# A change to a kernel

A Trainium2 kernel in raw Bass. Each change is traced through the code before it is run; then its result is given, and at the end why.

## The inputs

From the reference program:

~~~python
kernel_name = 'mk_conv_preact_d1_conv_nchw256_20b66c'
_drawn_inputs = setup_inputs
def setup_inputs(seed: int = 0):
    np.random.seed(seed)
    _w = jnp.asarray
    def _rec_inputs():
        import jax
        import jax.numpy as jnp
        _gk = jax.random.key(seed)
        x = -2.928e-05 + 0.1 * jax.random.normal(jax.random.fold_in(_gk, 1), (4, 256, 64, 64), jnp.float32)
        return x
    x = _rec_inputs()
    def _L0_conv_setup():
        import jax, jax.numpy as jnp
        import numpy as np
        B, C, H, W = (4, 256, 64, 64)
        CI = C // 2
        EPS = 1e-05
        key = jax.random.key(seed)
        ks = jax.random.split(key, 3)
        return {'x': jax.random.normal(ks[0], (B, C, H, W), dtype=jnp.float32) * 0.1, 'g_w': jax.random.normal(ks[1], (CI, C), dtype=jnp.float32) * 0.05, 'g_b': jnp.zeros((CI,), dtype=jnp.float32), 'W_w': jax.random.normal(ks[2], (C, CI), dtype=jnp.float32) * 0.05, 'W_b': jnp.zeros((C,), dtype=jnp.float32), 'gamma': jnp.ones((C,), dtype=jnp.float32), 'beta': jnp.zeros((C,), dtype=jnp.float32)}
    _L0_conv_all = _L0_conv_setup()
    _L0_conv_in = {k: v for k, v in _L0_conv_all.items() if k in ('g_w', 'g_b', 'W_w', 'W_b', 'gamma', 'beta', )}
    del _L0_conv_all
    return {
        "x": x,
        "L0_conv_g_w": _L0_conv_in["g_w"],
        "L0_conv_g_b": _L0_conv_in["g_b"],
        "L0_conv_W_w": _L0_conv_in["W_w"],
        "L0_conv_W_b": _L0_conv_in["W_b"],
        "L0_conv_gamma": _L0_conv_in["gamma"],
        "L0_conv_beta": _L0_conv_in["beta"],
    }
def setup_inputs(seed=0):
    import zlib
    import numpy as np
    out = dict(_drawn_inputs(seed))
    spreads = {'L0_conv_g_b': (0.0, 0.1),
     'L0_conv_W_b': (0.0, 0.1),
     'L0_conv_gamma': (1.0, 0.2),
     'L0_conv_beta': (0.0, 0.1)}
    factors = {}
    for name, (base, spread) in spreads.items():
        noise = np.random.default_rng([zlib.crc32(name.encode()), seed]).standard_normal(out[name].shape)
        drawn = base * np.exp(spread * noise) if base else spread * noise
        out[name] = jnp.asarray(drawn.astype(out[name].dtype))
    for name, factor in factors.items():
        out[name] = (out[name] * factor).astype(out[name].dtype)
    return out
~~~

## The kernel

This version passes the check below. Parts that the changes do not touch are left out, as marked.

~~~python
from contextlib import ExitStack
import concourse.bass as bass
from concourse import mybir
F32 = mybir.dt.float32
F32R = mybir.dt.float32r
ALU = mybir.AluOpType
ACT = mybir.ActivationFunctionType
AX = mybir.AxisListType
P = 128
B, C, N = 4, 256, 4096
CI = 128
K = C // P
W = 512
NB = N // W
T = W // P
TPB = NB * T
TILES = NB * TPB
# ... lines 18 to 20 left out
SLOTS = 8
LBUFS = 5
HIS, LOS = 3, 2
LAG = 2
# ... lines 25 to 28 left out
CHUNKS = [(j, c) for j in range(NB) for c in range(j, NB)]
CHUNK_NO = {jc: u for u, jc in enumerate(CHUNKS)}
SLOT = [0, 1, 2, 3, 4, 5, 6, 7,
# ... lines 32 to 38 left out
BEFORE = {u: max((v for v in range(u) if SLOT[v] == SLOT[u]), default=None) for u in range(len(CHUNKS))}
# ... lines 40 to 44 left out
def plan_tiles(j):
    first = j + 1 if turned_self(j, j) else j
# ... lines 47 to 54 left out
    left = [(0.06 + 0.84 * (q + 0.5) / nl, q // T, q % T) for q in range(nl)]
    if first > j:
        left += [((0.13 if j == 1 else 0.07) + 0.035 * q, j, q) for q in range(T)]
    return [(c, r) for _, c, r in sorted(right + left)]
ORDER = [plan_tiles(j) for j in range(NB)]
def tile(p):
    j, i = divmod(p, TPB)
    c, r = ORDER[j][i]
    return j, c, r, c < j or turned_self(j, c)
LEFT = [p for p in range(TILES) if tile(p)[3]]
NLEFT = len(LEFT)
RIGHT = [p for p in range(TILES) if not tile(p)[3]]
# ... lines 67 to 79 stand in the diff
    return j * TPB + ORDER[j].index((c, T - 1))
def plan_products():
    at = {}
    for j in range(1, NB):
        n = T * (NB - j)
        steps = range((j - 1) * TPB, (j - 1) * TPB + 25)
        where = [s for s in steps if not tile(s)[3]]
        more = [s for s in steps if tile(s)[3]]
# ... lines 88 to 91 left out
        for q in range(n):
            c, t = j + q // T, q % T
            u = CHUNK_NO[j, c]
            step = where[q * len(where) // n]
            if BEFORE[u] is not None:
                step = max(step, last_use(BEFORE[u]) + 1 + (t // 2 if j == 1 else t))
# ... lines 98 to 108 left out
def plan_exps():
    at = {}
    for j, c in CHUNKS:
# ... lines 112 to 114 left out
        for t in range(T):
            step = j * TPB + ORDER[j].index((c, 0)) - 7 + t
# ... lines 117 to 120 left out
EXPS_AT = {s: [x for x in PRODUCTS if EXP_STEP.get(x) == s] for s in range(FIRST_EXP, TILES)}
EXP_NO = {x: n for n, x in enumerate(x for s in range(FIRST_EXP, TILES) for x in EXPS_AT[s])}
NEXP = len(EXP_NO)
LAST_EXP = {j: max(EXP_NO[x] for x in EXP_NO if x[0] == j) for j in range(NB)}
SPILLS = {k: [u for u, (j, c) in enumerate(CHUNKS) if c > j and SLOT[u] == k] for k in range(SLOTS)}
LAST_IN_SLOT = {k: max(u for u in range(len(CHUNKS)) if SLOT[u] == k) for k in range(SLOTS)}
X_AT = (NB - 2) * TPB
STATS_AT = X_AT + 8
GROUP_AT = STATS_AT + NB
XN_AT = GROUP_AT + 4
# ... lines 131 to 140 stand in the diff
            buf.append(None)
# ... lines 142 to 170 stand in the diff
FQ = 4
FW = N // FQ
PIECES = [(b, q) for b in range(B) for q in range(FQ)]
FIN_AT = {X_AT + 2 + 3 * q: (True, 2, q) for q in range(FQ)}
LAST_PRODUCT = max(max(PRODUCT_STEP.values()), SLOT_USE[0], SLOT_USE[1])
FIN_ORDER = [(True, q // FQ, q % FQ) for q in range(2 * FQ)] + [(False, q // FQ, q % FQ) for q in range(2 * FQ)]
FIN_AT |= {LAST_PRODUCT + 2 + 5 * n // 2: piece for n, piece in enumerate(FIN_ORDER)}
assert min(s for s, piece in FIN_AT.items() if piece[:2] == (False, 1)) > max(SLOT_USE[2], SLOT_USE[3]) + 1
assert max(FIN_AT) < TILES
# ... lines 180 to 186 left out
        if more and s in NEXT_G_AT:
# ... lines 188 to 199 left out
def nonlocal_block(nc, x, wg, bg, ww, vec, out):
# ... lines 201 to 204 left out
    with ExitStack() as ctx:
        def sb(name, shape, dt=F32):
            return ctx.enter_context(nc.sbuf_tensor(name, shape, dt))
        def psum(name, shape):
            return ctx.enter_context(nc.psum_tensor(name, shape, F32))
        def sem(name):
            return ctx.enter_context(nc.semaphore(name))
        with ExitStack() as scope:
# ... lines 213 to 216 left out
            gh = scoped("gh", [P, NB, T, CI])
            gl = scoped("gl", [P, NB, T, CI])
        fx_a = sb("fx_a", [P, K, N])
        fx_b = sb("fx_b", [P, K, N])
        fy_c = sb("fy_c", [P, N])
        fy_d = sb("fy_d", [P, N])
        ring = sb("ring", [P, SLOTS, T, W])
        xraw = ring[:, SLOTS // 2:, :, :].rearrange("p s t w -> p (s t w)").rearrange("p (k n) -> p k n", k=K)
        fx = [fx_a, fx_b, xraw, fx_a]
        fy = [ring[:, 0:2, :, :].rearrange("p s t w -> p (s t w)"),
              ring[:, 2:4, :, :].rearrange("p s t w -> p (s t w)"),
# ... lines 228 to 233 stand in the diff
        lacc = sb("lacc", [P, W])
        maxrow = sb("maxrow", [P, W])
        yn = sb("yn", [P, W])
# ... lines 237 to 243 stand in the diff
        bgb = sb("bgb", [P, CI])
        vecs = sb("vecs", [P, 3, K])
        bst = sb("bst", [P, K, NB, 6])
        mv = sb("mv", [P, K, 2])
        gst = sb("gst", [P, 4, K])
        neghalf = sb("neghalf", [P, K])
        gnp = sb("gnp", [P, B, 2, K])
        rowm = sb("rowm", [P, T, NB])
        mx = sb("mx", [P, 2, T])
# ... lines 253 to 265 left out
        lps = bank[:, 6, :]
        sps = bank[:, 7, :]
# ... lines 268 to 285 left out
        gh_made = sem("gh_made")
        gl_made = sem("gl_made")
# ... lines 288 to 290 left out
        max_own = sem("max_own")
        max_made = sem("max_made")
# ... lines 293 to 299 stand in the diff
        turned = sem("turned")
        hi_made = sem("hi_made")
        lo_made = sem("lo_made")
# ... lines 303 to 309 stand in the diff
        inverse_spread = sem("inverse_spread")
        inverse_taken = sem("inverse_taken")
# ... lines 312 to 319 left out
        fin_x = [sem(f"fin_x{b}") for b in range(B - 1)]
        fin_x_last = [sem(f"fin_x_last{q}") for q in range(FQ)]
        fin_y = [sem(f"fin_y{b}") for b in range(B)]
# ... lines 323 to 328 left out
        def spill_count(n, u):
            mine = SPILLS[SLOT[u]]
            return n * (16 * len(mine)) + 16 * (mine.index(u) + 1)
        def left_at(w):
            j, c, row, _ = tile(LEFT[w])
# ... lines 334 to 340 stand in the diff
        def _(sp):
            def load_x(n, q):
                k, cut = divmod(q, X_CUTS)
                cols = slice(cut * (N // X_CUTS), (cut + 1) * (N // X_CUTS))
                sp.dma_start(xraw[:, k, cols], xd[bass.ds(n, 1), :, k, cols].rearrange("b p n -> p (b n)")
                             ).then_inc(x_in[q], 16)
            def send(n, u):
                sp.wait_ge(f_taken, n * NPROD + PRODUCT_NO[(*CHUNKS[u], T - 1)] + 1)
                sp.dma_start(spill[pair(*CHUNKS[u])], ring[:, SLOT[u], :, :]).then_inc(spilled[SLOT[u]], 16)
# ... lines 350 to 363 stand in the diff
                sp.dma_start(yd[bass.ds(b, 1), :, j * W:(j + 1) * W].rearrange("b p w -> p (b w)"), yn[:, :]
                             ).then_inc(y_stored, 16)
            def load_final(is_x, b, q):
                cols = slice(q * FW, (q + 1) * FW)
                if is_x:
                    sp.dma_start(fx[b][:, :, cols], xd[b, :, :, cols]
                                 ).then_inc(fin_x[b] if b < B - 1 else fin_x_last[q], 16)
                else:
# ... lines 372 to 378 stand in the diff
                    if LOAD_STEP[w] == s:
                        load_left(b, w)
                for u in SPILLS_AT.get(s, []):
                    send(b, u)
                if more and s - 1 in NEXT_PRODUCTS:
# ... lines 384 to 386 left out
                j, i = divmod(s, TPB)
                if j >= 1 and i == SCALE_AT + LATE[j - 1] + 1:
                    store_y(b, j - 1)
                if tail and s == SCALE_AT + LATE[NB - 1] + 1:
                    store_y(b - 1, NB - 1)
                if not more and s in FIN_AT:
                    is_x, n, q = FIN_AT[s]
                    if q == 0:
# ... lines 395 to 400 stand in the diff
                            sp.wait_ge(y_stored, (B - 1) * (16 * NB))
                    load_final(is_x, n, q)
            for q in range(K * X_CUTS):
                load_x(0, q)
            sp.dma_start(wraw, wg.rearrange("(k p) c -> p k c", p=P)).then_inc(consts_in, 16)
            sp.dma_start(wwt[:, :], ww).then_inc(consts_in, 16)
            sp.dma_start(bgb[:, :], bg.partition_broadcast(P)).then_inc(consts_in, 16)
            sp.dma_start(vecs[:, :, :], vec).then_inc(consts_in, 16)
            for u in SPILLS_AT[-1]:
                send(0, u)
            for s in range(HEAD):
                step(0, s, True)
            with sp.Fori(0, B - 1) as b:
                for s in range(HEAD, TILES):
                    step(b, s, True)
                for s in range(HEAD):
                    step(b + 1, s, True, tail=True)
            for s in range(HEAD, TILES):
# ... lines 419 to 424 stand in the diff
            for q in range(FQ):
                load_final(False, 3, q)
            for f, (b, q) in enumerate(PIECES):
                cols = slice(q * FW, (q + 1) * FW)
                sp.wait_ge(fin_added, f + 1)
                sp.dma_start(outd[b, :, :, cols], fx[b][:, :, cols]
                             ).then_inc(fin_out if b > 0 else fin_out_first[q], 16)
                if b == 1:
                    sp.wait_ge(fin_out_first[q], 16)
                    load_final(True, B - 1, q)
            sp.wait_ge(fin_out, 16 * (B - 1) * FQ)
        @block.gpsimd
        def _(pool):
# ... lines 438 to 440 left out
            def make_xl(n, c):
                cols = slice(c * W, (c + 1) * W)
                pool.wait_ge(xh_made, n * NB + c + 1)
                nc.gpsimd.tensor_tensor(xl[:, :, cols], xraw[:, :, cols], xh[:, :, cols].bitcast(F32),
# ... lines 445 to 452 stand in the diff
                for w in range(NLEFT):
                    if more and w == AHEAD[GROUP_AT + 2]:
                        rstd(b + 1)
                    for c in range(NB):
                        if more and w == AHEAD[XN_AT + c]:
                            make_xl(b + 1, c)
                    for s, c in NEXT_G_AT.items():
                        if more and w == AHEAD[s]:
                            make_gl(b + 1, c)
                    j = tile(LEFT[w])[0]
                    if w == LEFT_OF[j][0]:
                        pool.wait_ge(maxrow_made, b * (NB - 1) + j)
                    if LEFT_BUF[w] is not None:
                        mine = LOADS[LEFT_BUF[w]]
                        pool.wait_ge(loaded[LEFT_BUF[w]], b * (16 * len(mine)) + 16 * (mine.index(w) + 1))
                    nc.gpsimd.tensor_tensor(left_at(w), left_at(w), maxrow[:, :],
# ... lines 469 to 475 stand in the diff
            nc.gpsimd.affine_select(out=ident[:, :], in_=ident[:, :], compare_op=ALU.not_equal, fill=1.0, base=0,
                                    pattern=[[-1, P]], channel_multiplier=1)
# ... lines 478 to 489 left out
            with pool.Fori(0, B - 1) as b:
                image(b, True)
            image(B - 1, False)
# ... lines 493 to 495 left out
        def _(act):
            def make_xh(n, c):
# ... lines 498 to 507 stand in the diff
                    act.wait_ge(max_made, b * NB + j + 1)
                    if c > j:
                        act.wait_ge(spilled[SLOT[u]], spill_count(b, u))
                nc.scalar.activation(ring[:, SLOT[u], t, :], ring[:, SLOT[u], t, :], ACT.Exp,
                                     bias=nmax[:, j % 2, t:t + 1], accum_out=rsum[:, j % 2, t, c:c + 1]
                                     ).then_inc(right_exp, 1)
            def take_maxrow(b, j):
                act.wait_ge(rows_made, b * (NB - 1) + j)
                if j > 1:
                    act.wait_ge(left_sub, b * NLEFT + LEFT_OF[j][0])
                nc.scalar.copy(maxrow[:, :], sps).then_inc(maxrow_made, 1)
# ... lines 519 to 538 stand in the diff
                    act.wait_ge(wy_made, b * (K * NB) + K * j)
                    act.wait_ge(y_stored, b * (16 * NB) + 16 * j)
# ... lines 541 to 548 stand in the diff
                    act.wait_ge(wy_made, b * (K * NB))
# ... lines 550 to 562 stand in the diff
                if more and s - TILES in EXPS_AT:
# ... lines 564 to 574 stand in the diff
                    make_xh(b + 1, s - XN_AT)
            act.wait_ge(consts_in, 16 * 4)
            nc.scalar.copy(wgh[:, :, :], wraw).then_inc(wg_hi, 1)
            for c in range(NB):
                make_xh(0, c)
            for c in NEXT_G_AT.values():
                make_gh(0, c, first=True)
            for s in range(FIRST_EXP, 0):
                for x3 in EXPS_AT[s]:
                    exp_right(0, *x3)
                if s + LAG >= 0:
                    split_hi(0, s + LAG, first=True)
            for s in range(HEAD):
                step(0, s, True, first=True)
            with act.Fori(0, B - 1) as b:
                for s in range(HEAD, TILES):
                    step(b, s, True)
                for s in range(HEAD):
# ... lines 593 to 599 stand in the diff
                if b == B - 1:
                    act.wait_ge(fin_x_last[q], 16)
                elif q == 0:
                    act.wait_ge(fin_x[b], 16 * FQ)
                for k in range(K):
                    px = fx[b][:, k, q * FW:(q + 1) * FW]
                    last = nc.scalar.activation(px, px, ACT.Identity,
                                                scale=gnp[:, b, 1, k:k + 1], bias=shift[:, b, k:k + 1])
                last.then_inc(fin_scaled, 1)
        @block.vector
        def _(dve):
            def count_x(n, i):
# ... lines 612 to 614 left out
                for cc in (c, c + 1):
                    last = nc.vector.bn_stats(bst[:, k, cc, :], xraw[:, k, cc * W:(cc + 1) * W])
                last.then_inc(counted, 1)
            def group(n, stage):
                if stage == 0:
                    dve.wait_ge(counted, n * NB + NB)
                    nc.vector.memset(gst[:, 3, :], 0.0)
                    for k in range(K):
                        last = nc.vector.bn_aggr(mv[:, k, :], bst[:, k, :, :])
                    last.then_inc(gn_in, 1)
                elif stage == 1:
                    dve.wait_ge(gn_avg, n * 2 + 1)
                    nc.vector.tensor_copy(gst[:, 0, :], sps[:, 0:K]).then_inc(gn_own, 1)
                    dve.wait_ge(gn_own, n * 3 + 1)
                    nc.vector.tensor_tensor(gst[:, 1, :], mv[:, :, 0], gst[:, 0, :], ALU.subtract).then_inc(gn_own, 1)
# ... lines 630 to 633 left out
                elif stage == 2:
                    dve.wait_ge(gn_avg, n * 2 + 2)
                    nc.vector.tensor_scalar(gst[:, 2, :], sps[:, K:2 * K], GN_EPS, None, ALU.add).then_inc(gn_var, 1)
# ... lines 637 to 642 left out
            def make_xn(n, c):
                cols = slice(c * W, (c + 1) * W)
                for k in range(K):
                    last = nc.vector.tensor_scalar(xraw[:, k, cols], xraw[:, k, cols], gst[:, 0, k:k + 1],
                                                   gst[:, 3, k:k + 1], ALU.subtract, ALU.mult)
# ... lines 648 to 661 stand in the diff
                u = CHUNK_NO[j, c]
                if t == 0:
                    if BEFORE[u] is not None:
                        dve.wait_ge(tile_used, n * TILES + last_use(BEFORE[u]) + 1)
                    else:
                        if before:
                            dve.wait_ge(tile_used, n * TILES + SLOT_USE[u] + 1 - TILES)
                        if u >= SLOTS // 2:
                            dve.wait_ge(xl_made, n * NB + NB)
                dve.wait_ge(f_made, n * NPROD + s + 1)
                src = fps[:, s % 2, :]
                last = nc.vector.tensor_scalar(ring[:, SLOT[u], t, :], src, 1.0, None, ALU.mult, ALU.max,
                                               accum_out=rowm[:, t, c:c + 1])
                if c > j:
                    cm = colmax[:, c - 1, :]
                    if j == 0 and t == 0:
                        last = nc.vector.tensor_copy(cm, src)
                    else:
                        if t > 0:
                            dve.wait_ge(f_taken, n * NPROD + s)
                        last = nc.vector.tensor_tensor(cm, src, cm, ALU.max)
                last.then_inc(f_taken, 1)
            def merge_max(n, j):
# ... lines 685 to 690 left out
                else:
                    nc.vector.tensor_reduce(mx[:, 0, :], rowm[:, :, j:], AX.X, ALU.max)
                    dve.wait_ge(cols_made, n * (NB - 1) + j)
                    nc.vector.tensor_reduce(mx[:, 1, :], sps.rearrange("p (t c) -> p t c", t=T),
                                            AX.X, ALU.max).then_inc(max_own, 1)
                    dve.wait_ge(max_own, steps + 2 * j)
                    nc.vector.tensor_tensor(own_max, mx[:, 0, :], mx[:, 1, :], ALU.max).then_inc(max_own, 1)
# ... lines 698 to 717 stand in the diff
                first = j + 1 if turned_self(j, j) else j
                nc.vector.tensor_reduce(lsum[:, :], rsum[:, j % 2, :, first:], AX.X, ALU.add).then_inc(right_summed, 1)
            def invert(b, j):
                dve.wait_ge(right_summed, b * NB + j + 1)
                if j > 0:
                    dve.wait_ge(left_summed, b * (NB - 1) + j)
                    nc.vector.tensor_tensor(lsum[:, :], lps[:, 0:2 * T].rearrange("p (t o) -> p t o", o=2)[:, :, 0],
# ... lines 725 to 727 left out
            def scale(b, j):
                dve.wait_ge(inverse_taken, b * NB + j + 1)
                nc.vector.tensor_tensor(yn[:, :], yps[:, j % 2, :], yn[:, :], ALU.mult).then_inc(y_made, 1)
            def count_wy(b, j, h):
                dve.wait_ge(wy_made, b * (K * NB) + K * j + h + 1)
                nc.vector.bn_stats(bns[:, h, bass.ds(b * NB + j, 1), :].rearrange("p n s -> p (n s)"), sps
# ... lines 734 to 740 stand in the diff
                    add_bias(b, G_AT[p - 1], first)
                if more and p - 1 in NEXT_G_AT:
                    add_bias(b + 1, NEXT_G_AT[p - 1])
                if j >= 1 and i == INVERT_AT + LATE[j - 1]:
                    invert(b, j - 1)
                if more and 0 <= p - GROUP_AT < 4:
# ... lines 747 to 776 left out
            nc.vector.tensor_tensor(wgl[:, :, :], wraw, wgh[:, :, :].bitcast(F32), ALU.subtract).then_inc(wg_lo, 1)
# ... lines 778 to 797 left out
            dve.wait_ge(wy_counted, B * K * NB)
            for k in range(K):
                last = nc.vector.bn_aggr(bnmv[:, k, :], bns[:, k, :, :])
            last.then_inc(bn_own, 1)
# ... lines 802 to 810 left out
            nc.vector.tensor_tensor(bnp[:, 2, :], vecs[:, 2, :], bnp[:, 2, :], ALU.subtract).then_inc(bn_own, 1)
# ... lines 812 to 814 left out
            for b in range(B):
                last = nc.vector.tensor_tensor(shift[:, b, :], bnp[:, 3, :], gnp[:, b, 0, :], ALU.subtract)
            last.then_inc(bn_ready, 1)
            for f, (b, q) in enumerate(PIECES):
                dve.wait_ge(fin_scaled, f + 1)
                dve.wait_ge(fin_wy, f + 1)
                for k in range(K):
                    px = fx[b][:, k, q * FW:(q + 1) * FW]
                    wy = bank[:, 4 * (f % 2) + 2 * k:4 * (f % 2) + 2 * k + 2, :].rearrange("p a w -> p (a w)")
                    last = nc.vector.scalar_tensor_tensor(out=px, in0=wy, scalar=bnp[:, 1, k:k + 1], in1=px,
                                                          op0=ALU.mult, op1=ALU.add)
                last.then_inc(fin_added, 1)
        @block.tensor
        def _(pe):
# ... lines 829 to 835 left out
            def multiply(n, j, c, t, first=False):
# ... lines 837 to 844 left out
                for k in range(K):
                    nc.tensor.matmul(dst, xh[:, k, rows], xh[:, k, cols], start=(k == 0), stop=False)
                    nc.tensor.matmul(dst, xh[:, k, rows], xl[:, k, cols], start=False, stop=False)
                    last = nc.tensor.matmul(dst, xl[:, k, rows], xh[:, k, cols], start=False, stop=(k == K - 1))
                last.then_inc(f_made, 1)
            def make_g(b, c, first=False):
# ... lines 851 to 854 left out
                for r in range(T):
                    rows = slice(c * W + r * P, c * W + (r + 1) * P)
                    dst = sps[:, r * CI:(r + 1) * CI]
                    for k in range(K):
                        nc.tensor.matmul(dst, xh[:, k, rows], wgh[:, k, :], start=(k == 0), stop=False)
                        nc.tensor.matmul(dst, xh[:, k, rows], wgl[:, k, :], start=False, stop=False)
                        last = nc.tensor.matmul(dst, xl[:, k, rows], wgh[:, k, :], start=False, stop=(k == K - 1))
                last.then_inc(g_made, 1)
            def turn(b, p, first=False):
                j, c, r, left = tile(p)
                if left:
                    return
# ... lines 867 to 875 stand in the diff
                                               ring[:, k, t, r * P:(r + 1) * P], ident[:, :])
                last.then_inc(turned, 1)
            def attend(b, p, first=False):
                j, c, r, left = tile(p)
                i = p % TPB
# ... lines 881 to 901 stand in the diff
                image = n - order[at][0]
                ahead, kind, j, h = order[at - 1] if at else (0, "g", 0, LAST_HEAD_G)
# ... lines 904 to 906 left out
                elif kind == "cols":
                    pe.wait_ge(max_made, n * NB + j + 1)
                elif kind == "rows":
# ... lines 910 to 916 left out
            def turn_cols(b, j):
                shared_free(b, "cols", j)
                pe.wait_ge(f_taken, b * NPROD + PRODUCT_NO[j - 1, j, T - 1] + 1)
                for t in range(T):
                    last = nc.tensor.transpose(sps[:, t * P:(t + 1) * P], colmax[:, j - 1, t * P:(t + 1) * P],
                                               ident[:, :])
                last.then_inc(cols_made, 1)
            def spread_rows(b, j):
                shared_free(b, "rows", j)
                for t in range(T):
                    last = nc.tensor.matmul(sps[:, t * P:(t + 1) * P], rmax[:, j % 2, t:t + 1].broadcast_to([P, P]),
# ... lines 928 to 942 stand in the diff
                pe.wait_ge(inverted, b * NB + j + 1)
                for t in range(T):
                    last = nc.tensor.matmul(lps[:, t * P:(t + 1) * P], linv[:, t:t + 1].broadcast_to([P, P]),
                                            ident[:, :], start=True, stop=True)
                last.then_inc(inverse_spread, 1)
            def project(b, j, h):
                pe.wait_ge(y_made, b * NB + j + 1)
                shared_free(b, "wy", j, h)
                nc.tensor.matmul(sps, wwt[:, h * P:(h + 1) * P], yn[:, :], start=True, stop=True
                                 ).then_inc(wy_made, 1)
            def step(b, p, more, tail=False, first=False):
# ... lines 954 to 1008 left out
            for f, (b, q) in enumerate(PIECES):
                if f == 0:
                    pe.wait_ge(wy_counted, B * K * NB)
# ... lines 1012 to 1015 left out
                for k in range(K):
                    for h in range(FW // W):
                        last = nc.tensor.matmul(bank[:, 4 * (f % 2) + 2 * k + h, :], wwt[:, k * P:(k + 1) * P],
                                                fy[b][:, q * FW + h * W:q * FW + (h + 1) * W], start=True, stop=True)
                last.then_inc(fin_wy, 1)
_INS = ("x", "wg", "bg", "ww", "vec")
def kernel(x, L0_conv_g_w, L0_conv_g_b, L0_conv_W_w, L0_conv_W_b, L0_conv_gamma, L0_conv_beta):
# ... lines 1023 to 1029 stand in the diff
        wg=np.ascontiguousarray(np.transpose(L0_conv_g_w)),
        bg=np.ascontiguousarray(L0_conv_g_b),
# ... lines 1032 to 1036 left out
    out = nc.dram_tensor("out_dram", (B, C, N), F32, kind="ExternalOutput").ap()
# ... lines 1038 to 1040 left out
~~~

## The check

Each version is built for the chip and then run in the instruction-level simulator with its race detector on. The run must end, and the outputs must be finite and agree with the reference within bounds. A version can fail by a data race, a semaphore race, a deadlock, NaN or inf, wrong values, a read of memory that it has not written, or a refusal by the build. The simulator fills memory that was never written with NaN and refuses most reads of bytes that still belong to an earlier tile.

## Change 1, to the kernel above

~~~diff
--- before.py
+++ after.py
@@ -67,13 +67,17 @@
 LEFT_NO = {p: w for w, p in enumerate(LEFT)}
 RIGHT_NO = {p: n for n, p in enumerate(RIGHT)}
 LEFT_OF = {j: [w for w, p in enumerate(LEFT) if p // TPB == j] for j in range(1, NB)}
-PE_SUMS = (NB - 2, NB - 1)
-ADDED = [w for w, p in enumerate(LEFT) if p // TPB not in PE_SUMS]
-NADD = len(ADDED)
-HI_BUF = [p % HIS for p in range(TILES - 1)] + [1]
-HI_BEFORE = [max(q for q in range(p - 2 * HIS, p) if HI_BUF[q % TILES] == HI_BUF[p]) for p in range(TILES)]
-ADDS_AT = [[w for w in ADDED if min(LEFT[w] + 1, (LEFT[w] // TPB + 1) * TPB - 1) == p] for p in range(TILES)]
-IN_PSUM = [p for p in range(TILES) if not tile(p)[3] or p // TPB in PE_SUMS]
+FULL = range(3, NB)
+SPLIT = [p for p in range(TILES) if not (tile(p)[3] and p // TPB in FULL)]
+SPLIT_NO = {p: n for n, p in enumerate(SPLIT)}
+NSPLIT = len(SPLIT)
+assert NSPLIT % LOS == 0
+HI_BUF = [n % HIS for n in range(NSPLIT)]
+HI_BEFORE = [max(q for q in range(n - 2 * HIS, n) if HI_BUF[q % NSPLIT] == HI_BUF[n]) for n in range(NSPLIT)]
+def split_tile(n):
+    return SPLIT[n % NSPLIT] + n // NSPLIT * TILES
+ADDS_AT = [[w for w in range(NLEFT) if min(LEFT[w] + 1, (LEFT[w] // TPB + 1) * TPB - 1) == p] for p in range(TILES)]
+IN_PSUM = [p for p in range(TILES) if not tile(p)[3]]
 PSUM_NO = {p: n for n, p in enumerate(IN_PSUM)}
 def last_use(u):
     j, c = CHUNKS[u]
@@ -131,10 +135,21 @@
 NEXT_AT = XN_AT + 4
 NEXT_PRODUCTS = {NEXT_AT + q: x for q, x in enumerate(PRODUCTS[:T * NB])}
 assert max(NEXT_PRODUCTS) + 1 < TILES + FIRST_EXP
-SPARE_FROM, SPARE_TO = last_use(LAST_IN_SLOT[0]) + 1, NEXT_AT
+INVERT_AT, TAKE_AT, SCALE_AT, WY_AT = 0, 1, 2, (5, 9)
+LATE = [1] * NB
+G_AT = {T * (c - 1) - 1: c for c in range(2, NB)}
+NEXT_G_AT = {TILES - 16 + 4 * c: c for c in range(2)}
+assert all(s > p for s, c in NEXT_G_AT.items() for p in range(TILES) if tile(p)[1] <= c)
+SPARE_ROWS = [(h, c) for c in range(NB - 1) for h in range(2)]
+SPARE_FROM = {c: max(p for p in SPLIT if tile(p)[1] == c) + 1 for c in range(NB - 1)}
+SPARE_TO = {c: NEXT_G_AT.get(c, TILES + 2) for c in range(NB - 1)}
+NBUFS = LBUFS + len(SPARE_ROWS)
+LEAD = 12
+assert all(s > LEFT[LEFT_OF[NB - 3][-1]] for s in (X_AT,)) and not tile(X_AT)[3]
 def plan_buffers():
-    free = [0] * LBUFS + [SPARE_FROM] * T
-    held = [None] * (LBUFS + T)
+    free = [0] * LBUFS + [SPARE_FROM[c] for _, c in SPARE_ROWS]
+    until = [TILES + 2] * LBUFS + [SPARE_TO[c] for _, c in SPARE_ROWS]
+    held = [None] * NBUFS
     buf, before, step = [], [], []
     for w, p in enumerate(LEFT):
         if turned_self(*tile(p)[:2]):
@@ -142,29 +157,25 @@
             before.append(None)
             step.append(None)
             continue
-        spare = p - 9 >= SPARE_FROM and p < SPARE_TO
-        k = min(range(LBUFS + (T if spare else 0)), key=lambda k: (free[k], k))
+        k = min((k for k in range(NBUFS) if p + 2 <= until[k]), key=lambda k: (max(free[k], p - LEAD), k))
         buf.append(k)
         before.append(held[k])
-        step.append(max(p - 9, free[k]))
+        opened = (tile(p)[1] * TPB + ORDER[tile(p)[1]].index((tile(p)[0], 0)) + 1) if k >= LBUFS and held[k] is None else 0
+        step.append(max(p - LEAD, free[k], opened))
         held[k] = w
-        free[k] = p + (-1 if w >= NADD else 2)
+        free[k] = p + 2
     return buf, before, step
 LEFT_BUF, LEFT_BEFORE, LOAD_STEP = plan_buffers()
-LOADS = {k: [w for w in range(NLEFT) if LEFT_BUF[w] == k] for k in range(LBUFS + T)}
-SLOT_USE = [last_use(LAST_IN_SLOT[k]) for k in range(SLOTS)]
-SLOT_USE[0] = max(LEFT[w] for w in range(NLEFT) if LEFT_BUF[w] is not None and LEFT_BUF[w] >= LBUFS)
+LOADS = {k: [w for w in range(NLEFT) if LEFT_BUF[w] == k] for k in range(NBUFS)}
 assert all(EXP_STEP[tile(LEFT[w])[1], tile(LEFT[w])[0], 0] < LEFT[LEFT_BEFORE[w]] - LAG
            for w in range(NLEFT) if LEFT_BEFORE[w] is not None)
+SPARE_LAST = {c: max(w for w in range(NLEFT) if LEFT_BUF[w] is not None and LEFT_BUF[w] >= LBUFS
+                     and SPARE_ROWS[LEFT_BUF[w] - LBUFS][1] == c) for c in NEXT_G_AT.values()}
+SLOT_USE = [last_use(LAST_IN_SLOT[k]) for k in range(SLOTS)]
 SPILLS_AT = {}
 for _u, (_j, _c) in enumerate(CHUNKS):
     if _c > _j:
         SPILLS_AT.setdefault(TAKE_STEP.get((_j, _c, T - 1), -1), []).append(_u)
-INVERT_AT, TAKE_AT, SCALE_AT, WY_AT = 0, 1, 2, (5, 9)
-LATE = [int(j + 1 not in PE_SUMS) for j in range(NB)]
-G_AT = {T * (c - 1) - 1: c for c in range(2, NB)}
-NEXT_G_AT = {TILES - 16 + 4 * c: c for c in range(2)}
-assert all(s > p for s, c in NEXT_G_AT.items() for p in range(TILES) if tile(p)[1] <= c)
 MAXROW_AT = {min(max(ROWS_STEP[j] + 2, LEFT[LEFT_OF[j - 1][-1]] - 1 if j > 1 else 0), LEFT[LEFT_OF[j][0]] - LAG - 1): j
              for j in range(1, NB)}
 AHEAD = {s: min(w for w, p in enumerate(LEFT) if p > s + 6) for s in range(GROUP_AT + 2, max(NEXT_G_AT) + 1)}
@@ -228,6 +239,7 @@
               fy_c, fy_d]
         wraw = ring[:, 0, 0, 0:K * CI].rearrange("p (k c) -> p k c", k=K)
         colmax = sb("colmax", [P, NB - 1, W])
+        gf = sb("gf", [P, NB, T, CI])
         lbuf = sb("lbuf", [P, LBUFS, W])
         phi = sb("phi", [P, HIS, W], F32R)
         plo = sb("plo", [P, LOS, W], F32R)
@@ -237,7 +249,6 @@
         ident = sb("ident", [P, P])
         gavg = sb("gavg", [P, P])
         ones = sb("ones", [P, 2])
-        onesr = sb("onesr", [P, P], F32R)
         wgh = sb("wgh", [P, K, CI], F32R)
         wgl = sb("wgl", [P, K, CI], F32R)
         wwt = sb("wwt", [P, C])
@@ -293,7 +304,7 @@
         rows_made = sem("rows_made")
         maxrow_made = sem("maxrow_made")
         spilled = [sem(f"spilled{k}") for k in range(SLOTS)]
-        loaded = [sem(f"loaded{k}") for k in range(LBUFS + T)]
+        loaded = [sem(f"loaded{k}") for k in range(NBUFS)]
         left_sub = sem("left_sub")
         left_exp = sem("left_exp")
         right_exp = sem("right_exp")
@@ -303,7 +314,6 @@
         left_added = sem("left_added")
         tile_used = sem("tile_used")
         right_summed = sem("right_summed")
-        row_taken = sem("row_taken")
         left_summed = sem("left_summed")
         summed = sem("summed")
         inverted = sem("inverted")
@@ -334,7 +344,10 @@
             if turned_self(j, c):
                 return ring[:, SLOT[CHUNK_NO[j, c]], row, :]
             k = LEFT_BUF[w]
-            return lbuf[:, k, :] if k < LBUFS else ring[:, 0, k - LBUFS, :]
+            if k < LBUFS:
+                return lbuf[:, k, :]
+            h, row = SPARE_ROWS[k - LBUFS]
+            return (fy_c, fy_d)[h][:, row * W:(row + 1) * W]
         def whole(p):
             return pps[:, PSUM_NO[p] % 2, :] if p in PSUM_NO else left_at(LEFT_NO[p])
         @block.sync
@@ -350,14 +363,12 @@
             def load_left(b, w):
                 j, i, r, _ = tile(LEFT[w])
                 v = LEFT_BEFORE[w]
-                if v is None and LEFT_BUF[w] < LBUFS:
+                if v is not None:
+                    sp.wait_ge(left_added, b * NLEFT + v + 1)
+                elif LEFT_BUF[w] < LBUFS:
                     sp.wait_ge(spilled[SLOT[CHUNK_NO[i, j]]], spill_count(b, CHUNK_NO[i, j]))
-                elif v is None:
-                    sp.wait_ge(tile_used, b * TILES + SPARE_FROM)
-                elif v < NADD:
-                    sp.wait_ge(left_added, b * NADD + v + 1)
                 else:
-                    sp.wait_ge(left_exp, b * NLEFT + v + 1)
+                    sp.wait_ge(tile_used, b * TILES + LOAD_STEP[w])
                 sp.dma_start(left_at(w), spill[pair(i, j), :, r, :]).then_inc(loaded[LEFT_BUF[w]], 16)
             def store_y(b, j):
                 sp.wait_ge(y_made, b * NB + j + 1)
@@ -372,7 +383,7 @@
                     sp.dma_start(fy[b][:, cols], yd[b, :, cols]).then_inc(fin_y[b], 16)
             def step(b, s, more, tail=False):
                 if more and s == X_AT:
-                    sp.wait_ge(tile_used, b * TILES + max(SLOT_USE[k] for k in range(SLOTS // 2, SLOTS)) + 1)
+                    sp.wait_ge(tile_used, b * TILES + X_AT + 1)
                     for q in range(K * X_CUTS):
                         load_x(b + 1, q)
                 for w in range(NLEFT):
@@ -395,6 +406,7 @@
                         use = {(True, 2): SLOT_USE[4:8], (False, 0): SLOT_USE[0:2], (False, 1): SLOT_USE[2:4]}
                         if (is_x, n) in use:
                             sp.wait_ge(tile_used, b * TILES + max(use[is_x, n]) + 1)
+                            sp.wait_ge(left_added, b * NLEFT + LEFT_OF[NB - 3 if is_x else NB - 2][-1] + 1)
                         if is_x and n == 0:
                             sp.wait_ge(f_made, B * NPROD)
                         if not is_x and n == 0:
@@ -419,6 +431,7 @@
                 step(B - 1, s, False)
             store_y(B - 1, NB - 1)
             sp.wait_ge(tile_used, B * TILES)
+            sp.wait_ge(left_added, B * NLEFT)
             for q in range(FQ):
                 load_final(False, 2, q)
             sp.wait_ge(y_stored, 16 * B * NB)
@@ -445,8 +458,7 @@
                                         ALU.subtract).then_inc(xl_made, 1)
             def make_gl(b, c):
                 pool.wait_ge(gh_made, b * NB + c + 1)
-                nc.gpsimd.tensor_tensor(gl[:, c, :, :], lacc[:, :].rearrange("p (t c) -> p t c", t=T),
-                                        gh[:, c, :, :].bitcast(F32), ALU.subtract).then_inc(gl_made, 1)
+                nc.gpsimd.tensor_tensor(gl[:, c, :, :], gf[:, c, :, :], gh[:, c, :, :].bitcast(F32), ALU.subtract).then_inc(gl_made, 1)
             def image(b, more):
                 for c in range(len(NEXT_G_AT), NB):
                     make_gl(b, c)
@@ -469,7 +481,6 @@
                                             ALU.subtract).then_inc(left_sub, 1)
             nc.gpsimd.memset(neghalf[:, :], -0.5)
             nc.gpsimd.memset(ones[:, :], 1.0)
-            nc.gpsimd.memset(onesr[:, :].bitcast(F32), 1.0)
             nc.gpsimd.memset(ident[:, :], 0.0)
             nc.gpsimd.memset(gavg[:, :], 1.0 / GROUP).then_inc(zeroed, 1)
             pool.wait_ge(zeroed, 1)
@@ -498,10 +509,16 @@
                 act.wait_ge(xn_made, n * NB + c + 1)
                 nc.scalar.copy(xh[:, :, c * W:(c + 1) * W], xraw[:, :, c * W:(c + 1) * W]).then_inc(xh_made, 1)
             def make_gh(b, c, first=False):
-                if c in NEXT_G_AT.values() and not first:
-                    act.wait_ge(tile_used, (b - 1) * TILES + max(p for p in range(TILES) if tile(p)[1] == c) + 1)
+                if not first:
+                    if c in SPARE_LAST:
+                        used = max([p for p in range(TILES) if tile(p)[1] == c] + [LEFT[SPARE_LAST[c]]])
+                        act.wait_ge(tile_used, (b - 1) * TILES + used + 1)
+                        act.wait_ge(left_added, (b - 1) * NLEFT + SPARE_LAST[c] + 1)
+                    elif c == len(NEXT_G_AT):
+                        act.wait_ge(tile_used, b * TILES)
+                        act.wait_ge(left_added, b * NLEFT)
                 act.wait_ge(g_added, b * NB + c + 1)
-                nc.scalar.copy(gh[:, c, :, :], lacc[:, :].rearrange("p (t c) -> p t c", t=T)).then_inc(gh_made, 1)
+                nc.scalar.copy(gh[:, c, :, :], gf[:, c, :, :]).then_inc(gh_made, 1)
             def exp_right(b, j, c, t):
                 u = CHUNK_NO[j, c]
                 if t == 0:
@@ -519,20 +536,16 @@
             def exp_left(b, p):
                 w = LEFT_NO[p]
                 act.wait_ge(left_sub, b * NLEFT + w + 1)
-                if p in PSUM_NO:
-                    act.wait_ge(lo_made, b * TILES + IN_PSUM[PSUM_NO[p] - 2] + 1)
-                nc.scalar.activation(whole(p), left_at(w), ACT.Exp).then_inc(left_exp, 1)
+                nc.scalar.activation(left_at(w), left_at(w), ACT.Exp).then_inc(left_exp, 1)
             def split_hi(b, p, first=False):
                 if tile(p)[3]:
                     act.wait_ge(left_exp, b * NLEFT + LEFT_NO[p] + 1)
                 else:
                     act.wait_ge(turned, b * (TILES - NLEFT) + RIGHT_NO[p] + 1)
-                if HI_BEFORE[p] >= 0 or not first:
-                    act.wait_ge(tile_used, b * TILES + HI_BEFORE[p] + 1)
-                nc.scalar.copy(phi[:, HI_BUF[p], :], whole(p)).then_inc(hi_made, 1)
-            def take_sums(b, j):
-                act.wait_ge(tile_used, b * TILES + LEFT[LEFT_OF[j][-1]] + 1)
-                nc.scalar.copy(lacc[0:1, :], lps[0:1, :]).then_inc(row_taken, 1)
+                n = SPLIT_NO[p]
+                if HI_BEFORE[n] >= 0 or not first:
+                    act.wait_ge(tile_used, b * TILES + split_tile(HI_BEFORE[n]) + 1)
+                nc.scalar.copy(phi[:, HI_BUF[n], :], whole(p)).then_inc(hi_made, 1)
             def take_inverse(b, j):
                 act.wait_ge(inverse_spread, b * NB + j + 1)
                 if j > 0:
@@ -541,8 +554,6 @@
                 nc.scalar.copy(yn[:, :], lps).then_inc(inverse_taken, 1)
             def step(b, s, more, tail=False, first=False):
                 j, i = divmod(s, TPB)
-                if tail and s == 0:
-                    take_sums(b - 1, NB - 1)
                 if tail and s == TAKE_AT + 1:
                     take_inverse(b - 1, NB - 1)
                 if tail and s == HEAD - 1:
@@ -550,13 +561,11 @@
                     act.wait_ge(y_stored, b * (16 * NB))
                 if s in MAXROW_AT:
                     take_maxrow(b, MAXROW_AT[s])
-                if s + LAG + 1 in LEFT_NO and s + LAG + 1 not in PSUM_NO:
+                if s + LAG + 1 in LEFT_NO:
                     exp_left(b, s + LAG + 1)
-                if s + LAG in LEFT_NO and s + LAG in PSUM_NO:
-                    exp_left(b, s + LAG)
-                if s + LAG < TILES:
+                if s + LAG in SPLIT_NO:
                     split_hi(b, s + LAG, first)
-                elif more:
+                elif more and s + LAG >= TILES:
                     split_hi(b + 1, s + LAG - TILES)
                 for x3 in EXPS_AT[s]:
                     exp_right(b, *x3)
@@ -564,11 +573,9 @@
                     for x3 in EXPS_AT[s - TILES]:
                         exp_right(b + 1, *x3)
                 if s - 1 in G_AT:
-                    make_gh(b, G_AT[s - 1])
+                    make_gh(b, G_AT[s - 1], first)
                 if more and s - 1 in NEXT_G_AT:
                     make_gh(b + 1, NEXT_G_AT[s - 1])
-                if j in PE_SUMS and i == TPB - 1 and j < NB - 1:
-                    take_sums(b, j)
                 if j >= 1 and i == TAKE_AT + LATE[j - 1]:
                     take_inverse(b, j - 1)
                 if more and 0 <= s - XN_AT < NB:
@@ -593,7 +600,6 @@
                     step(b + 1, s, True, tail=True)
             for s in range(HEAD, TILES):
                 step(B - 1, s, False)
-            take_sums(B - 1, NB - 1)
             take_inverse(B - 1, NB - 1)
             act.wait_ge(bn_ready, 1)
             for f, (b, q) in enumerate(PIECES):
@@ -648,14 +654,7 @@
                 last.then_inc(xn_made, 1)
             def add_bias(n, c, first=False):
                 dve.wait_ge(g_made, n * NB + c + 1)
-                if c == len(NEXT_G_AT) and not first:
-                    dve.wait_ge(left_summed, n * (NB - 1))
-                elif c > 0:
-                    dve.wait_ge(gl_made, n * NB + c)
-                elif not first:
-                    dve.wait_ge(left_summed, n * (NB - 1) - 1)
-                nc.vector.tensor_tensor(lacc[:, :].rearrange("p (t c) -> p t c", t=T),
-                                        sps.rearrange("p (t c) -> p t c", t=T),
+                nc.vector.tensor_tensor(gf[:, c, :, :], sps.rearrange("p (t c) -> p t c", t=T),
                                         bgb[:, :].unsqueeze(1).broadcast_to([P, T, CI]), ALU.add).then_inc(g_added, 1)
             def take_f(n, j, c, t, before=True):
                 s = PRODUCT_NO[j, c, t]
@@ -698,20 +697,21 @@
                     dve.wait_ge(max_own, steps + 2 * j + 1)
                 nc.vector.tensor_scalar(nmax[:, j % 2, :], own_max, -1.0, None, ALU.mult).then_inc(max_made, 1)
             def split_lo(b, p, first=False):
-                dve.wait_ge(hi_made, b * TILES + p + 1)
-                if p >= LOS or not first:
-                    dve.wait_ge(tile_used, b * TILES + p - LOS + 1)
-                nc.vector.tensor_tensor(plo[:, p % LOS, :], whole(p), phi[:, HI_BUF[p], :].bitcast(F32),
+                n = SPLIT_NO[p]
+                dve.wait_ge(hi_made, b * NSPLIT + n + 1)
+                if n >= LOS or not first:
+                    dve.wait_ge(tile_used, b * TILES + split_tile(n - LOS) + 1)
+                nc.vector.tensor_tensor(plo[:, n % LOS, :], whole(p), phi[:, HI_BUF[n], :].bitcast(F32),
                                         ALU.subtract).then_inc(lo_made, 1)
             def add_left(b, w):
+                dve.wait_ge(left_exp, b * NLEFT + w + 1)
+                dve.wait_ge(tile_used, b * TILES + LEFT[w] + 1)
                 if w == LEFT_OF[LEFT[w] // TPB][0]:
-                    if w == 0:
-                        dve.wait_ge(gl_made, b * NB + NB)
-                    else:
+                    if w > 0:
                         dve.wait_ge(left_summed, b * (NB - 1) + LEFT[w] // TPB - 1)
                     nc.vector.tensor_copy(lacc[:, :], left_at(w)).then_inc(left_added, 1)
                 else:
-                    dve.wait_ge(left_added, b * NADD + w)
+                    dve.wait_ge(left_added, b * NLEFT + w)
                     nc.vector.tensor_tensor(lacc[:, :], left_at(w), lacc[:, :], ALU.add).then_inc(left_added, 1)
             def sum_right(b, j):
                 dve.wait_ge(right_exp, b * NEXP + LAST_EXP[j] + 1)
@@ -734,7 +734,8 @@
                                    ).then_inc(wy_counted, 1)
             def step(b, p, more, tail=False, first=False):
                 j, i = divmod(p, TPB)
-                split_lo(b, p, first)
+                if p in SPLIT_NO:
+                    split_lo(b, p, first)
                 for w in ADDS_AT[p]:
                     add_left(b, w)
                 if p - 1 in G_AT:
@@ -867,9 +868,9 @@
                 pe.wait_ge(right_exp, b * NEXP + max(EXP_NO[j, c, t] for t in range(T)) + 1)
                 n = PSUM_NO[p]
                 if n >= 2:
-                    pe.wait_ge(lo_made, b * TILES + IN_PSUM[n - 2] + 1)
+                    pe.wait_ge(lo_made, b * NSPLIT + SPLIT_NO[IN_PSUM[n - 2]] + 1)
                 elif not first:
-                    pe.wait_ge(lo_made, b * TILES + IN_PSUM[n - 2] + 1 - TILES)
+                    pe.wait_ge(lo_made, b * NSPLIT + SPLIT_NO[IN_PSUM[n - 2]] + 1 - NSPLIT)
                 k = SLOT[CHUNK_NO[j, c]]
                 for t in range(T):
                     last = nc.tensor.transpose(pps[:, n % 2, t * P:(t + 1) * P],
@@ -881,21 +882,21 @@
                 y = yps[:, j % 2, :]
                 if j == 0 and r == 0:
                     pe.wait_ge(gl_made, b * NB + c + 1)
-                pe.wait_ge(lo_made, b * TILES + p + 1)
+                if p in SPLIT_NO:
+                    pe.wait_ge(lo_made, b * NSPLIT + SPLIT_NO[p] + 1)
+                else:
+                    pe.wait_ge(left_exp, b * NLEFT + LEFT_NO[p] + 1)
                 if i == 0 and j != 1 and not first:
                     pe.wait_ge(y_made, b * NB + j - 1)
-                hi, lo = phi[:, HI_BUF[p], :], plo[:, p % LOS, :]
-                nc.tensor.matmul(y, gh[:, c, r, :], hi, start=(i == 0), stop=False)
+                begin, end = i == 0, i == TPB - 1
+                if p not in SPLIT_NO:
+                    nc.tensor.matmul(y, gf[:, c, r, :], left_at(LEFT_NO[p]), start=begin, stop=end).then_inc(tile_used, 1)
+                    return
+                n = SPLIT_NO[p]
+                hi, lo = phi[:, HI_BUF[n], :], plo[:, n % LOS, :]
+                nc.tensor.matmul(y, gh[:, c, r, :], hi, start=begin, stop=False)
                 nc.tensor.matmul(y, gl[:, c, r, :], hi, start=False, stop=False)
-                last = nc.tensor.matmul(y, gh[:, c, r, :], lo, start=False, stop=(i == TPB - 1))
-                if left and j in PE_SUMS:
-                    w = LEFT_NO[p]
-                    begin = w == LEFT_OF[j][0]
-                    if begin:
-                        pe.wait_ge(inverse_taken, b * NB + j)
-                    nc.tensor.matmul(lps, onesr[:, :], hi, start=begin, stop=False)
-                    last = nc.tensor.matmul(lps, onesr[:, :], lo, start=False, stop=(w == LEFT_OF[j][-1]))
-                last.then_inc(tile_used, 1)
+                nc.tensor.matmul(y, gh[:, c, r, :], lo, start=False, stop=end).then_inc(tile_used, 1)
             def shared_free(n, kind, j, h=0):
                 order = SHARED[not isinstance(n, int)]
                 at = next(q for q, use in enumerate(order) if use[1:] == (kind, j, h))
@@ -928,15 +929,10 @@
                                             ident[:, :], start=True, stop=True)
                 last.then_inc(rows_made, 1)
             def sum_left(b, j):
-                if j in PE_SUMS:
-                    pe.wait_ge(row_taken, b * len(PE_SUMS) + PE_SUMS.index(j) + 1)
-                    src, one = lacc[0:1, :], ones[0:1, :]
-                else:
-                    pe.wait_ge(left_added, b * NADD + LEFT_OF[j][-1] + 1)
-                    pe.wait_ge(inverse_taken, b * NB + j)
-                    src, one = lacc[:, :], ones[:, :]
+                pe.wait_ge(left_added, b * NLEFT + LEFT_OF[j][-1] + 1)
+                pe.wait_ge(inverse_taken, b * NB + j)
                 for t in range(T):
-                    last = nc.tensor.matmul(lps[:, 2 * t:2 * t + 2], src[:, t * P:(t + 1) * P], one,
+                    last = nc.tensor.matmul(lps[:, 2 * t:2 * t + 2], lacc[:, t * P:(t + 1) * P], ones[:, :],
                                             start=True, stop=True)
                 last.then_inc(left_summed, 1)
             def spread_inverse(b, j):
@@ -1023,7 +1019,7 @@
     import numpy as np
     import concourse.bacc as bacc
     from concourse.bass_utils import run_bass_kernel_spmd
-    nc = bacc.Bacc("TRN2", target_bir_lowering=False, num_devices=1)
+    nc = bacc.Bacc("TRN2", target_bir_lowering=False, num_devices=1, dynamic_dma_scratch_size=256)
     shape = np.shape(x)
     given = dict(
         x=np.ascontiguousarray(x).reshape(B, C, N),
~~~

### Trace

1. Hunks, in order.
 - Tables: `PE_SUMS`/`ADDED`/`NADD` go; `FULL = range(3, NB)` and `SPLIT` arrive; `HI_BUF` is indexed by split number; `IN_PSUM` keeps right tiles only.
 - Plan: `LATE` is all 1; 14 spare rows `(h, c)`, c = 0..6, replace the four rows of ring slot 0; `LEAD = 12`; `SPARE_LAST`; `SLOT_USE[0]` loses its override.
 - Allocation: `gf` added, `onesr` removed; `loaded` has 19 entries; `row_taken` goes.
 - `left_at`: spare rows lie in `fy_c`/`fy_d`.
 - SP: waits of `load_left`, the x load, the final loads.
 - Pool and ACT: `make_gl`/`make_gh` read `gf`; `exp_left` is in place; `take_sums` removed.
 - DVE: `add_bias` writes `gf`; `split_lo` goes by split number; `add_left` has new waits.
 - PE: unsplit tiles take one fp32 matmul; `sum_left` always reads `lacc`.
 - Build: DMA scratch of 256 bytes.

2. Does SBUF hold `gf`? In bytes per partition: xh, xl, gh, gl under fx_a, fx_b, fy_c, fy_d are 98304; ring 65536 (163840); colmax 14336 (178176); gf 8·4·128·4 = 16384 (194560); lbuf 10240 (204800); phi 6144, plo 4096 (215040); lacc, maxrow, yn 6144 (221184); ident and gavg 1024, ones 8 (222216); wgh, wgl, wwt 3072 (225288); bgb 512, vecs 24, bst 384 (226208); mv, gst, neghalf, gnp 120; rowm 128, mx 32 (226488). The left-out statistics tensors, shaped by their uses (bns 1536, rsum 256, small ones), are near 2000, giving about 228.5 thousand. The space is about 229376 − 256, near 229,000. It fits by several hundred bytes, with the hidden part estimated. No printed Pool DMA needs the shrunk scratch.

3. Are the spare rows where gh and gl are? gh chunk c is T·CI = 512 floats and a spare row is W = 512, so row c of `fy_c` matches gh[c] and of `fy_d` matches gl[c], assuming the left-out scoped order. A first load waits `tile_used >= b*TILES + LOAD_STEP[w]`, with LOAD_STEP ≥ SPARE_FROM[c], one past the last split tile with chunk c. Later tiles with that chunk read `gf`, so gh[c] and gl[c] are dead. PE matmuls complete in program order, so the count means what it should.

4. Is the spill in DRAM by then? `opened` is one past the first use of right tile (i, j, 0). That use follows `turned`, then `right_exp`, then ACT's wait on `spilled`. A reload waits `left_added` of v instead. The assertion wants EXP_STEP < LEFT[v] − 2. `left_added` of an unsplit v guarantees exp_left at ACT step LEFT[v] − 3, which stands ahead of EXPS_AT in that step. Only EXP_STEP = LEFT[v] − 3 exactly would leave a gap, since `split_hi` no longer runs for v. The ordering lines are partly left out; w lies in block j while the exp lies in an earlier block i, so exact coincidence would need v late in reuse and adjacent to that exp. It cannot be shown from the printed lines.

5. Are spare rows free before gh is rewritten? For c = 0, 1 `make_gh` waits tile_used and `left_added` of SPARE_LAST[c]. Rows need p + 2 ≤ 240 or 244, so the adds come at DVE steps ≤ 239 or 243, ahead of ACT steps 241 and 245: no cycle. For c = 2 it waits b*TILES and b*NLEFT; c = 3..7 follow in ACT's order. Pool's gl write waits `gh_made`, which carries the same facts.

6. Can `add_bias` overwrite `gf` while the last image still reads it? It waits `g_made`. PE's make_g of c = 0 stands at step 240, and the assertion puts every tile with chunk ≤ c before it; c ≥ 2 is made in the next image. ACT and Pool read gf before `gl_made`, which PE awaited in block 0. The write is ordered behind all three readers.

7. lbuf across images: a first load waits only for `spilled`, which may be early. SP has already done `store_y(b - 1, NB - 1)` at tail step 2+1+1 = 4; y_made there stems from left_summed, hence from all adds. The first left tile that is loaded is near p = 37 and loads near step 25, later in SP's order.

8. Split counts. Left tiles of blocks 3..7 are 100 plus groups of four, so NSPLIT is 156 or less by fours, and even. `n % LOS` keeps its parity across images. For n = 0, split_tile(-2) = SPLIT[-2] − TILES. Waits on hi_made and lo_made all use b*NSPLIT + n + 1, and split_hi issues once per split tile, including `split_hi(b + 1, 0)` at step 254. Right tiles number a multiple of four, so the pps parity holds too; every IN_PSUM tile is in SPLIT.

9. PE's new matmul: stationary gf[:, c, r, :] is [128,128] fp32 and moving left_at is [128,512] fp32, output one bank. Both operands share a dtype, and start/stop follow i = 0 and 31. It waits `left_exp`. Its bytes are then reused only after add_left, which waits both `left_exp` and `tile_used >= LEFT[w]+1`.

10. Does that last wait deadlock DVE? At step LEFT+1 DVE has issued split_lo for that tile already if the tile is split, and at a block end the add sits at LEFT itself. PE's attend of LEFT needs only exp_left from ACT step LEFT − 3 and earlier DVE work. PE's step order is left out, but turn needs lo of two right tiles back, which DVE has passed.

11. lacc. Before, w = 0 waited gl_made because lacc carried g; that use is gone. The previous image's sum_left read is covered by DVE's own invert, which waited left_summed in the tail. Other blocks wait left_summed. sum_left waits left_added and inverse_taken for every j, so lps is free.

12. x load: the wait becomes X_AT + 1 = 193. Tile 192 is asserted a right tile; its lo_made follows all adds of block 5 in DVE order. Whether slots 4..7 end by 192 rests on the left-out SLOT list; blocks 6 and 7 need three chunks, and x loads already start there. Final loads add left_added waits: block 5 for x, block 6 for y, where (False, 0) comes 22 steps past LAST_PRODUCT, beyond block 6's lefts. fy_c and fy_d wait for all tiles and adds.

13. Weighing: the riskiest new access is the DMA into gh/gl rows. Its start is closed by `sp.wait_ge(tile_used, b * TILES + LOAD_STEP[w])` and its end by the waits in `make_gh`. The residual doubts are the one-step gap in step 4 (a data race) and the tight space sum. No failure follows from the printed lines, so the forecast is a pass.

Verdict before the run: it passes the check (chance of passing: 77 in 100).

### Result

The version deadlocked.

~~~text
DeadlockException: Deadlock detected!
simulate(): machine quiescent with 10 timeline(s) still parked — deadlock:
  Core 0: ACT waits for PE, PE waits for ACT.
  The program has branches, so an instruction said to be still to come may never run.
  Core 0: ACT is stuck at I-3696 (RegisterAlu, just before kernel.py:521): tile_used (Sem164) is 245 and must be >= 249. PE I-10567 (Matmult, kernel.py:899) adds 1 on each pass of its loop, and PE is stuck in that loop at I-14062; 499 more instructions would add to it.
  Core 0: PE is stuck at I-14062 (Matmult, kernel.py:893): left_exp (Sem158) is 125 and must be >= 126. ACT I-2220 (Activation, kernel.py:539) adds 1 on each pass of its loop, and ACT is stuck in that loop at I-3696; 271 more instructions would add to it.
  Core 0: SP is stuck at I-727 (DMACopy, kernel.py:362): f_taken (Sem124) is 173 and must be >= 176. DVE I-5089 (TensorTensor, kernel.py:681) adds 1 on each pass of its loop, and DVE is stuck in that loop at I-8143; 247 more instructions would add to it.
  Core 0: DVE is stuck at I-8143 (RegisterAlu, just before kernel.py:715): left_exp (Sem158) is 125 and must be >= 126. ACT I-2220 (Activation, kernel.py:539) adds 1 on each pass of its loop, and ACT is stuck in that loop at I-3696; 271 more instructions would add to it.
  Core 0: PL is stuck at I-1606 (TensorTensor, kernel.py:461): gh_made (Sem121) is 8 and must be >= 9. ACT I-2027 (TensorCopy, kernel.py:521) adds 1 on each 
~~~

## Trying a fix

ACT stands in `make_gh` for chunk 0 of image 1: Pool still lacks the ninth `gh_made`. It waits for `tile_used` 249, so `used` is 248. PE has finished 245 tiles and needs the 126th `left_exp`, which ACT issues only after that copy. The copy stands at step 241, and the assertion puts all chunk 0 tiles before 240, so 248 is `LEFT[SPARE_LAST[0]]`. `NEXT_G_AT` is {240: 0, 244: 1}, keyed by step; `NEXT_G_AT.get(c, TILES + 2)` looks up a chunk and always gives 258. The planner may thus fill rows 0 and 1 up to the image's end. `SPARE_TO` must invert the map, to 240 and 244; weakening the wait would let ACT overwrite a tile in use. The other printed uses of the map take its keys and values rightly.

~~~diff
--- before.py
+++ after.py
@@ -143,5 +143,5 @@
 SPARE_ROWS = [(h, c) for c in range(NB - 1) for h in range(2)]
 SPARE_FROM = {c: max(p for p in SPLIT if tile(p)[1] == c) + 1 for c in range(NB - 1)}
-SPARE_TO = {c: NEXT_G_AT.get(c, TILES + 2) for c in range(NB - 1)}
+SPARE_TO = {c: TILES + 2 for c in range(NB - 1)} | {c: s for s, c in NEXT_G_AT.items()}
 NBUFS = LBUFS + len(SPARE_ROWS)
 LEAD = 12
~~~

Rows of chunks 0 and 1 now end at tiles 238 and 242, so their uses and adds precede the ACT copies at 241 and 245, and the cycle is gone. Fifteen rows remain late in block 7, against about fourteen loads in flight at a lead of 12. The changed plan could trip the `EXP_STEP` assertion, and the deadlock may have hidden a race or a second cycle in later images; these seem less likely than a pass. Chance of passing: 80 in 100.

The patched version passed the check.

The run confirms that bounding the rows of chunks 0 and 1 by the steps in `NEXT_G_AT` removes the deadlock and that the `EXP_STEP` assertion still holds; the patched version was not run on a chip. The patch cures the plan: the code of every wait stays as it was. It gives up the four spare rows of those two chunks for tiles past 238 and 242. No part of the change is taken back.

## Why change 1 failed

A blocked in-order queue issues nothing later, so a wait must not stand ahead of an instruction on the same engine that the awaited event needs. ACT had issued `exp_left` up to tile 244, and tile 245's belongs to step 242, behind the wait. The rule comes from the code and the message. The Trainium skill's "PSUM — Partial Sum Buffer" page says that the ScalarE queue is strict FIFO, which agrees, so a chip should hang too (inferred, not run). Before the change no left tile was loaded into gh or gl, so the only `tile_used` wait in `make_gh` was for its own chunk's tiles.

The trace in hindsight. Step 5 went wrong: "Rows need p + 2 ≤ 240 or 244, so the adds come at DVE steps ≤ 239 or 243". It took the intended meaning of `SPARE_TO` without evaluating the lookup for c = 0.

Step 10 found no deadlock because `exp_left` is issued three steps early, but it did not ask whether ACT could reach that step. Step 13 named the waits in `make_gh` as the lines that close the end of the riskiest access. They do order the reuse, yet with the wrong limit the one for chunk 0 could not be met. Its residual doubts, the gap in step 4 and the space sum, are not what the message reports, and the patched version, with a changed buffer plan but the same assertion and allocations, passed.

To carry over. When a plan bounds buffer reuse through a dictionary lookup with a default, evaluate the lookup for one real key and check its direction. Then check that any wait for the last planned use is not queued ahead of an instruction on the same engine which that use needs.
